# Fused AdaLN conditioning, ternary FFN, GRU scan and top-1 expert FFN as one hand-synchronised five-engine kernel

A Trainium2 kernel in raw Bass, reviewed for correctness before it was run.

## The reference

~~~python
import numpy as np
import jax
import jax.numpy as jnp
def _softmax(x, axis=-1):
    return jax.nn.softmax(x, axis=axis)
def _gelu(x):
    return jax.nn.gelu(x, approximate=True)
def _silu(x):
    return jax.nn.silu(x)
def _sigmoid(x):
    return jax.nn.sigmoid(x)
def _layernorm(x, axis=-1, eps=1e-05):
    m = jnp.mean(x, axis=axis, keepdims=True)
    v = jnp.var(x, axis=axis, keepdims=True)
    return (x - m) / jnp.sqrt(v + eps)
def _scatter_add(tgt, idx, src, axis=0):
    return tgt.at[idx].add(src)
def _segment_sum(src, seg, n):
    return jax.ops.segment_sum(src, seg, n)
kernel_name = 'mk_adaln_ffn_d2_seqx_r8_43008f'
def setup_inputs(seed: int=0):
    np.random.seed(seed)
    _w = jnp.asarray
    def _rec_inputs():
        import jax
        import jax.numpy as jnp
        _rk = jax.random.key(seed)
        x = -0.0003929 + 0.9999 * jax.random.normal(jax.random.fold_in(_rk, 1), (16, 128, 128), jnp.float32)
        _lenS = 128 - jax.random.randint(jax.random.fold_in(_rk, 7), (16,), 0, max(1, 128 // 4) + 1, jnp.int32)
        _lenS2 = 128 - jax.random.randint(jax.random.fold_in(_rk, 8), (16,), 0, max(1, 128 // 4) + 1, jnp.int32)
        fside_Bx1x1024x16_0 = 0.00222621 + 0.99962 * jax.random.normal(jax.random.fold_in(_rk, 11), (16, 1, 128, 16), jnp.float32)
        cond_1024 = -0.00745576 + 0.997402 * jax.random.normal(jax.random.fold_in(_rk, 12), (16, 128), jnp.float32)
        return (x, fside_Bx1x1024x16_0, cond_1024)
    x, fside_Bx1x1024x16_0, cond_1024 = _rec_inputs()
    def _L0_cond_setup():
        import jax, jax.numpy as jnp
        import numpy as np
        B, F_, IN, OUT, R = (32, 64, 128, 128, 16)
        key = jax.random.key(seed)
        ks = jax.random.split(key, 6)
        x = jax.random.normal(ks[0], (B, F_, IN), dtype=jnp.float32)
        u = jax.random.normal(ks[1], (B, 1, OUT, R), dtype=jnp.float32)
        v = jax.random.normal(ks[2], (B, 1, IN, R), dtype=jnp.float32)
        b = jax.random.normal(ks[3], (B, 1, OUT), dtype=jnp.float32)
        lim = 1.0 / np.sqrt(IN)
        W = jax.random.uniform(ks[4], (OUT, IN), minval=-lim, maxval=lim, dtype=jnp.float32)
        fc_bias = jax.random.uniform(ks[5], (OUT,), minval=-lim, maxval=lim, dtype=jnp.float32)
        return {'x': x, 'u': u, 'v': v, 'b': b, 'W': W, 'fc_bias': fc_bias}
    _L0_cond_all = _L0_cond_setup()
    _L0_cond_in = {k: v for k, v in _L0_cond_all.items() if k in ('W', 'fc_bias')}
    del _L0_cond_all
    def _L0_ffn_setup():
        import jax, jax.numpy as jnp
        import numpy as np
        EPS = 1e-05
        def _quantize(W):
            gamma = jnp.mean(jnp.abs(W))
            return jnp.clip(jnp.round(W / (gamma + EPS)), -1.0, 1.0)
        key = jax.random.key(seed)
        k_x, k_w1, k_b1, k_w2, k_b2 = jax.random.split(key, 5)
        n_embd = 128
        d_ff = 4 * n_embd
        B, S = (4, 512)
        bound1 = 1.0 / np.sqrt(n_embd)
        bound2 = 1.0 / np.sqrt(d_ff)
        x = jax.random.normal(k_x, (B, S, n_embd), dtype=jnp.float32)
        W1 = jax.random.uniform(k_w1, (d_ff, n_embd), jnp.float32, -bound1, bound1)
        b1 = jax.random.uniform(k_b1, (d_ff,), jnp.float32, -bound1, bound1)
        W2 = jax.random.uniform(k_w2, (n_embd, d_ff), jnp.float32, -bound2, bound2)
        b2 = jax.random.uniform(k_b2, (n_embd,), jnp.float32, -bound2, bound2)
        return {'x': x, 'W1': W1, 'b1': b1, 'W2': W2, 'b2': b2}
    _L0_ffn_all = _L0_ffn_setup()
    _L0_ffn_in = {k: v for k, v in _L0_ffn_all.items() if k in ('W1', 'b1', 'W2', 'b2')}
    del _L0_ffn_all
    def _L1_cond_setup():
        import jax, jax.numpy as jnp
        import numpy as np
        B, T, C = (64, 64, 128)
        key = jax.random.key(seed)
        ks = jax.random.split(key, 17)
        s_in = 1.0 / np.sqrt(C)
        def lin(kw, kb, fan_in):
            s = 1.0 / np.sqrt(fan_in)
            W = jax.random.uniform(kw, (C, fan_in), jnp.float32, -s, s)
            b = jax.random.uniform(kb, (C,), jnp.float32, -s, s)
            return (W, b)
        Wxz, bxz = lin(ks[0], ks[1], C)
        Whz, bhz = lin(ks[2], ks[3], C)
        Wxr, bxr = lin(ks[4], ks[5], C)
        Whr, bhr = lin(ks[6], ks[7], C)
        Wxh, bxh = lin(ks[8], ks[9], C)
        Whh, bhh = lin(ks[10], ks[11], C)
        Whq, bhq = lin(ks[12], ks[13], C)
        X = jax.random.normal(ks[14], (B, T, C), jnp.float32)
        h0 = jax.random.normal(ks[15], (B, C), jnp.float32)
        return {'X': X, 'h0': h0, 'Wxz': Wxz, 'bxz': bxz, 'Whz': Whz, 'bhz': bhz, 'Wxr': Wxr, 'bxr': bxr, 'Whr': Whr, 'bhr': bhr, 'Wxh': Wxh, 'bxh': bxh, 'Whh': Whh, 'bhh': bhh, 'Whq': Whq, 'bhq': bhq}
    _L1_cond_all = _L1_cond_setup()
    _L1_cond_in = {k: v for k, v in _L1_cond_all.items() if k in ('Wxz', 'bxz', 'Whz', 'bhz', 'Wxr', 'bxr', 'Whr', 'bhr', 'Wxh', 'bxh', 'Whh', 'bhh', 'Whq', 'bhq')}
    del _L1_cond_all
    def _L1_ffn_setup():
        import jax, jax.numpy as jnp
        import numpy as np
        B, K, D = (128, 32, 128)
        E = 32
        H = int(D * 0.25)
        def _rsqrt_uniform(key, shape, d):
            bound = d ** (-0.5)
            return jax.random.uniform(key, shape, jnp.float32, -bound, bound)
        key = jax.random.key(seed)
        ks = jax.random.split(key, 7)
        return {'x': jax.random.normal(ks[0], (B, K, D), jnp.float32), 'router_w': _rsqrt_uniform(ks[1], (E, D), D), 'router_b': _rsqrt_uniform(ks[2], (E,), D), 'weights1': _rsqrt_uniform(ks[3], (E, D, H), H), 'bias1': _rsqrt_uniform(ks[4], (E, H), H), 'weights2': _rsqrt_uniform(ks[5], (E, H, D), D), 'bias2': _rsqrt_uniform(ks[6], (E, D), D)}
    _L1_ffn_all = _L1_ffn_setup()
    _L1_ffn_in = {k: v for k, v in _L1_ffn_all.items() if k in ('router_w', 'router_b', 'weights1', 'bias1', 'weights2', 'bias2')}
    del _L1_ffn_all
    return {'x': x, 'fside_Bx1x1024x16_0': fside_Bx1x1024x16_0, 'cond_1024': cond_1024, 'L0_cond_W': _L0_cond_in['W'], 'L0_cond_fc_bias': _L0_cond_in['fc_bias'], 'L0_ffn_W1': _L0_ffn_in['W1'], 'L0_ffn_b1': _L0_ffn_in['b1'], 'L0_ffn_W2': _L0_ffn_in['W2'], 'L0_ffn_b2': _L0_ffn_in['b2'], 'L1_cond_Wxz': _L1_cond_in['Wxz'], 'L1_cond_bxz': _L1_cond_in['bxz'], 'L1_cond_Whz': _L1_cond_in['Whz'], 'L1_cond_bhz': _L1_cond_in['bhz'], 'L1_cond_Wxr': _L1_cond_in['Wxr'], 'L1_cond_bxr': _L1_cond_in['bxr'], 'L1_cond_Whr': _L1_cond_in['Whr'], 'L1_cond_bhr': _L1_cond_in['bhr'], 'L1_cond_Wxh': _L1_cond_in['Wxh'], 'L1_cond_bxh': _L1_cond_in['bxh'], 'L1_cond_Whh': _L1_cond_in['Whh'], 'L1_cond_bhh': _L1_cond_in['bhh'], 'L1_cond_Whq': _L1_cond_in['Whq'], 'L1_cond_bhq': _L1_cond_in['bhq'], 'L1_ffn_router_w': _L1_ffn_in['router_w'], 'L1_ffn_router_b': _L1_ffn_in['router_b'], 'L1_ffn_weights1': _L1_ffn_in['weights1'], 'L1_ffn_bias1': _L1_ffn_in['bias1'], 'L1_ffn_weights2': _L1_ffn_in['weights2'], 'L1_ffn_bias2': _L1_ffn_in['bias2']}
def reference(x, fside_Bx1x1024x16_0, cond_1024, L0_cond_W, L0_cond_fc_bias, L0_ffn_W1, L0_ffn_b1, L0_ffn_W2, L0_ffn_b2, L1_cond_Wxz, L1_cond_bxz, L1_cond_Whz, L1_cond_bhz, L1_cond_Wxr, L1_cond_bxr, L1_cond_Whr, L1_cond_bhr, L1_cond_Wxh, L1_cond_bxh, L1_cond_Whh, L1_cond_bhh, L1_cond_Whq, L1_cond_bhq, L1_ffn_router_w, L1_ffn_router_b, L1_ffn_weights1, L1_ffn_bias1, L1_ffn_weights2, L1_ffn_bias2):
    import jax
    import jax.numpy as jnp
    def _L0_cond_ref(x, u, v, b, W, fc_bias):
        import jax, jax.numpy as jnp
        import numpy as np
        B, F_, IN, OUT, R = (32, 64, 128, 128, 16)
        inch = x.shape[-1]
        r = v.shape[-1]
        z1 = jnp.einsum('bfi,bir->bfr', x, v[:, 0]) / inch
        z = jnp.einsum('bfr,bor->bfo', z1, u[:, 0]) / r
        y = jnp.einsum('bfi,oi->bfo', x, W) + fc_bias + z + b
        return jax.nn.gelu(y, approximate=False)
    def _L0_ffn_ref(x, W1, b1, W2, b2):
        import jax, jax.numpy as jnp
        import numpy as np
        EPS = 1e-05
        def _quantize(W):
            gamma = jnp.mean(jnp.abs(W))
            return jnp.clip(jnp.round(W / (gamma + EPS)), -1.0, 1.0)
        Wq1 = _quantize(W1)
        Wq2 = _quantize(W2)
        h = jax.nn.relu(jnp.einsum('bsd,fd->bsf', x, Wq1) + b1)
        out = jnp.einsum('bsf,df->bsd', h, Wq2) + b2
        return out
    def _L1_cond_ref(X, h0, Wxz, bxz, Whz, bhz, Wxr, bxr, Whr, bhr, Wxh, bxh, Whh, bhh, Whq, bhq):
        import jax, jax.numpy as jnp
        import numpy as np
        B, T, C = (64, 64, 128)
        Xz = jnp.einsum('btc,hc->tbh', X, Wxz) + bxz
        Xr = jnp.einsum('btc,hc->tbh', X, Wxr) + bxr
        Xh = jnp.einsum('btc,hc->tbh', X, Wxh) + bxh
        def step(H, xs):
            xz, xr, xh = xs
            Z = jax.nn.sigmoid(xz + H @ Whz.T + bhz)
            R = jax.nn.sigmoid(xr + H @ Whr.T + bhr)
            H_tilda = jnp.tanh(xh + R * H @ Whh.T + bhh)
            H_new = Z * H + (1.0 - Z) * H_tilda
            Y = H_new @ Whq.T + bhq
            return (H_new, Y)
        _, Ys = jax.lax.scan(step, h0, (Xz, Xr, Xh))
        return jnp.transpose(Ys, (1, 0, 2))
    def _L1_ffn_ref(x, router_w, router_b, weights1, bias1, weights2, bias2):
        import jax, jax.numpy as jnp
        import numpy as np
        B, K, D = (128, 32, 128)
        E = 32
        H = int(D * 0.25)
        def _rsqrt_uniform(key, shape, d):
            bound = d ** (-0.5)
            return jax.random.uniform(key, shape, jnp.float32, -bound, bound)
        b, k, d = x.shape
        x_flat = x.reshape(-1, d)
        n = x_flat.shape[0]
        logits = x_flat @ router_w.T + router_b
        routed_idx = jnp.argmax(logits, axis=-1)
        def expert_mlp(w1, b1, w2, b2):
            h = jax.nn.relu(x_flat @ w1 + b1)
            return jax.nn.relu(h @ w2 + b2)
        y_all = jax.vmap(expert_mlp)(weights1, bias1, weights2, bias2)
        out_flat = y_all[routed_idx, jnp.arange(n)]
        return out_flat.reshape(b, k, d)
    x = x + _L0_ffn_ref(_L0_cond_ref(x, fside_Bx1x1024x16_0, fside_Bx1x1024x16_0, cond_1024[:, None, :], L0_cond_W, L0_cond_fc_bias), L0_ffn_W1, L0_ffn_b1, L0_ffn_W2, L0_ffn_b2)
    x = x + _L1_ffn_ref(_L1_cond_ref(x, cond_1024, L1_cond_Wxz, L1_cond_bxz, L1_cond_Whz, L1_cond_bhz, L1_cond_Wxr, L1_cond_bxr, L1_cond_Whr, L1_cond_bhr, L1_cond_Wxh, L1_cond_bxh, L1_cond_Whh, L1_cond_bhh, L1_cond_Whq, L1_cond_bhq), L1_ffn_router_w, L1_ffn_router_b, L1_ffn_weights1, L1_ffn_bias1, L1_ffn_weights2, L1_ffn_bias2)
    return x
_drawn_inputs = setup_inputs
def setup_inputs(seed=0):
    import zlib
    import numpy as np
    out = dict(_drawn_inputs(seed))
    spreads = {}
    factors = {'fside_Bx1x1024x16_0': 2.842,
     'L0_ffn_b1': 8.0,
     'L0_ffn_b2': 8.0,
     'L1_cond_Wxz': 8.0,
     'L1_cond_bxz': 8.0,
     'L1_cond_Whz': 8.0,
     'L1_cond_bhz': 8.0,
     'L1_cond_Wxr': 8.0,
     'L1_cond_bxr': 184.841,
     'L1_cond_Whr': 24.315,
     'L1_cond_bhr': 200.0,
     'L1_cond_Wxh': 8.0,
     'L1_cond_bxh': 8.0,
     'L1_cond_Whh': 8.0,
     'L1_cond_bhh': 8.0,
     'L1_cond_Whq': 8.0,
     'L1_cond_bhq': 8.0,
     'L1_ffn_router_w': 8.0,
     'L1_ffn_router_b': 8.0,
     'L1_ffn_weights1': 8.0,
     'L1_ffn_bias1': 54.938,
     'L1_ffn_weights2': 8.0,
     'L1_ffn_bias2': 182.352}
    for name, (base, spread) in spreads.items():
        noise = np.random.default_rng([zlib.crc32(name.encode()), seed]).standard_normal(out[name].shape)
        drawn = base * np.exp(spread * noise) if base else spread * noise
        out[name] = jnp.asarray(drawn.astype(out[name].dtype))
    for name, factor in factors.items():
        out[name] = (out[name] * factor).astype(out[name].dtype)
    return out
~~~

## The kernel

A first version; none has passed the check yet.

The kernel runs both layers in one launch, with channels on partitions and tokens in (time, batch) order. A low-rank-corrected dense layer, exact GELU and a ternary FFN give `x1`. A 128-step GRU then runs in eight unrolled chunks of 16 steps. The next chunk's FFN and gate projections, and the previous chunk's routing and expert work, fill the gaps between GRU steps. The gate biases and `bias2` enter through three-term bf16 splits, and unselected experts are switched off by adding -1e30 before the ReLU.

~~~python
from contextlib import ExitStack
import numpy as np
import concourse.bass as bass
from concourse import mybir
F32 = mybir.dt.float32
BF16 = mybir.dt.bfloat16
U32 = mybir.dt.uint32
ALU = mybir.AluOpType
ACT = mybir.ActivationFunctionType
AX = mybir.AxisListType
B, T, C = 16, 128, 128
R = 16
FF = 4 * C
NF = FF // C
E, HE = 32, 32
NE = E * HE // 128
STEPS = 16
K = T // STEPS
N = STEPS * B
EPS = 1e-5
LOW_RANK_SCALE = 1.0 / (C * R)
OFF = 1e30
V_FC, V_COND, V_B1, V_B2, V_BHQ, V_E1 = 0, 1, 1 + B, 1 + B + NF, 2 + B + NF, 3 + B + NF
NV = V_E1 + NE
WXR, WXZ, WXH, WHR, WHZ, WHH, WHQ = range(7)
GATES = 3
def cols(k, n=N):
    return slice(k * n, (k + 1) * n) if isinstance(k, int) else bass.ds(k * n, n)
def build(nc, xT, vT, early, vectors, ffn, gru, gate_bias, consts, expand, router,
          w1, w2, bias2, outT):
    ctx = ExitStack()
    with ctx:
        def sb(name, shape, dt=F32):
            return ctx.enter_context(nc.sbuf_tensor(name, shape, dt))
        def bank(name):
            return ctx.enter_context(nc.psum_tensor(name, [128, 512], F32))
        def sem(name):
            return ctx.enter_context(nc.semaphore(name))
        x_sb = sb("x_sb", [128, B, T])
        v_sb = sb("v_sb", [R, B, C])
        wt_sb = sb("wt_sb", [128, C])
        vec = sb("vec", [128, NV])
        ffn_sb = sb("ffn_sb", [128, 2, FF])
        gru_sb = sb("gru_sb", [128, 7, C])
        gb_sb = sb("gb_sb", [3, 2, GATES, C])
        const_sb = sb("const_sb", [128, 128 + 96 + 3])
        expand_sb = sb("expand_sb", [E, NE * 128])
        router_sb = sb("router_sb", [128, 2, E])
        w1_sb = sb("w1_sb", [128, NE * 128])
        w2_sb = sb("w2_sb", [128, NE, C])
        b2_sb = sb("b2_sb", [96, C])
        weff = sb("weff", [128, B, C])
        seq_bias = sb("seq_bias", [128, B])
        pre = sb("pre", [128, 2, 4, T])
        g = sb("g", [128, T * B])
        ones = sb("ones", [128, 128])
        ones3 = sb("ones3", [3, N], BF16)
        asum = sb("asum", [128, 2])
        gam = sb("gam", [128, 2])
        thr = sb("thr", [128, 2])
        nthr = sb("nthr", [128, 2])
        below = sb("below", [128, 2, FF])
        wq = sb("wq", [128, 2, FF])
        gsum = sb("gsum", [3, GATES * C])
        gres = sb("gres", [3, 2, GATES * C])
        gpart = sb("gpart", [3, 3, GATES * C], BF16)
        gpick = sb("gpick", [3, 2, GATES * C], BF16)
        gbias3 = sb("gbias3", [3, GATES * C], BF16)
        ident = sb("ident", [128, 128], BF16)
        expand_off = sb("expand_off", [E, NE * 128], BF16)
        b2res = sb("b2res", [96, 2, C])
        b2part = sb("b2part", [96, 3, C], BF16)
        b2pick = sb("b2pick", [96, 2, C], BF16)
        bias2_3 = sb("bias2_3", [96, C], BF16)
        x1 = sb("x1", [128, T * B])
        hid = sb("hid", [128, 4, N])
        hist = sb("hist", [128, 2, N])
        y_sb = sb("y_sb", [128, N])
        lg = sb("lg", [128, 2, E])
        top = sb("top", [128, 2, 8])
        idx = sb("idx", [128, 2, 8], U32)
        pen = sb("pen", [128, 2, 96], BF16)
        penT = sb("penT", [E, N], BF16)
        maskT = sb("maskT", [96, N], BF16)
        res = sb("res", [128, 2, N])
        r_sb = sb("r_sb", [128, 2, B])
        z_sb = sb("z_sb", [128, 2, B])
        cand = sb("cand", [128, 2, B])
        keep = sb("keep", [128, 2, B])
        rh = sb("rh", [128, 2, B])
        zh = sb("zh", [128, 2, B])
        m = sb("m", [128, 2, B])
        R_bank = [bank("R0"), bank("R1")]
        ZH_bank = [bank("ZH0"), bank("ZH1")]
        F_bank = [bank("F0"), bank("F1")]
        O_bank = bank("O")
        L_bank = bank("L")
        maskT_ps = L_bank[:, 320:320 + N // 2].bitcast(BF16)
        x_in = [sem(f"x_in{i}") for i in range(4)]
        v_in, early_in, vec_in, ffn_in, gru_in = (sem(n) for n in
            ("v_in", "early_in", "vec_in", "ffn_in", "gru_in"))
        gb_in, const_in, expand_in, router_in, w1_in, w2_in, b2_in = (sem(n) for n in
            ("gb_in", "const_in", "expand_in", "router_in", "w1_in", "w2_in", "b2_in"))
        ones_set = sem("ones_set")
        vv_mm, weff_made, pre_mm, pre_made, g_made = (sem(n) for n in
            ("vv_mm", "weff_made", "pre_mm", "pre_made", "g_made"))
        bias_made, asum_made, gamma_mm, thr_step, below_made, wq_made = (sem(n) for n in
            ("bias_made", "asum_made", "gamma_mm", "thr_step", "below_made", "wq_made"))
        gb_step, b2_step, ident_made, expand_made = (sem(n) for n in
            ("gb_step", "b2_step", "ident_made", "expand_made"))
        ffn_hid_mm, ffn_relu, ffn_out_mm, x1_made = (sem(n) for n in
            ("ffn_hid_mm", "ffn_relu", "ffn_out_mm", "x1_made"))
        proj_mm = sem("proj_mm")
        whq_mm, y2_made, logit_mm, logits_made, top_made, idx_made, pen_made = (sem(n) for n in
            ("whq_mm", "y2_made", "logit_mm", "logits_made", "top_made", "idx_made", "pen_made"))
        turn_mm, masks_made, exp_hid_mm, exp_relu, exp_out_mm, res_made, out_sent = (sem(n) for n in
            ("turn_mm", "masks_made", "exp_hid_mm", "exp_relu", "exp_out_mm", "res_made", "out_sent"))
        r_mm, z_mm, cand_mm = sem("r_mm"), sem("z_mm"), sem("cand_mm")
        r_made, z_made, cand_made = sem("r_made"), sem("z_made"), sem("cand_made")
        rh_made, zh_made, keep_made, m_made, h_made = (sem(n) for n in
            ("rh_made", "zh_made", "keep_made", "m_made", "h_made"))
        block = ctx.enter_context(nc.Block())
        def hist_col(par, t):
            if t < 0:
                par, t = 1 - par, STEPS - 1
            return hist[:, par, t * B:(t + 1) * B]
        @block.sync
        def _(sp):
            sp.dma_start(v_sb[:], vT).then_inc(v_in, 16)
            for i in range(4):
                sp.dma_start(x_sb[:, 4 * i:4 * i + 4, :], xT[:, 4 * i:4 * i + 4, :]).then_inc(x_in[i], 16)
            sp.dma_start(gb_sb[:], gate_bias).then_inc(gb_in, 16)
            sp.dma_start(const_sb[:], consts).then_inc(const_in, 16)
            sp.dma_start(router_sb[:], router).then_inc(router_in, 16)
            sp.dma_start(w2_sb[:], w2).then_inc(w2_in, 16)
            sp.dma_start(b2_sb[:], bias2).then_inc(b2_in, 16)
            def store(f, par):
                sp.wait_ge(res_made, f + 1)
                sp.dma_start(outT[:, cols(f)], res[:, par, :]).then_inc(out_sent, 16)
                sp.wait_ge(out_sent, 16 * f + 16)
            for f in range(K):
                store(f, f % 2)
        @block.gpsimd
        def _(pool):
            nc.gpsimd.memset(ones[:], 1.0).then_inc(ones_set, 1)
            nc.gpsimd.memset(ones3[:], 1.0).then_inc(ones_set, 1)
        @block.scalar
        def _(act):
            act.dma_start(wt_sb[:], early).then_inc(early_in, 16)
            act.dma_start(vec[:], vectors).then_inc(vec_in, 16)
            act.dma_start(ffn_sb[:], ffn).then_inc(ffn_in, 16)
            act.dma_start(gru_sb[:], gru).then_inc(gru_in, 16)
            act.dma_start(expand_sb[:], expand).then_inc(expand_in, 16)
            act.dma_start(w1_sb[:], w1).then_inc(w1_in, 16)
            def ffn_hidden_relu(n, j):
                act.wait_ge(ffn_hid_mm, n * NF + j + 1)
                nc.scalar.activation(hid[:, j, :], F_bank[j % 2][:, 0:N], ACT.Relu,
                                     bias=vec[:, V_B1 + j:V_B1 + j + 1]).then_inc(ffn_relu, 1)
            def y_evacuate(q):
                act.wait_ge(whq_mm, q + 1)
                nc.scalar.activation(y_sb[:], L_bank[:, 0:N], ACT.Identity,
                                     bias=vec[:, V_BHQ:V_BHQ + 1]).then_inc(y2_made, 1)
            def expert_relu(q, c):
                act.wait_ge(exp_hid_mm, q * NE + c + 1)
                nc.scalar.activation(hid[:, c % 4, :], F_bank[c % 2][:, 0:N], ACT.Relu,
                                     bias=vec[:, V_E1 + c:V_E1 + c + 1]).then_inc(exp_relu, 1)
            for i in range(4):
                act.wait_ge(pre_made, i + 1)
                nc.scalar.activation(g[:].rearrange("p (t b) -> p b t", b=B)[:, 4 * i:4 * i + 4, :],
                                     pre[:, i % 2, :, :], ACT.Gelu).then_inc(g_made, 1)
            for j in range(NF):
                ffn_hidden_relu(0, j)
            def gru_chunk(k, par, experts, ffn):
                for t in range(STEPS):
                    p = t % 2
                    act.wait_ge(r_mm, k * STEPS + t + 1)
                    nc.scalar.activation(r_sb[:, p, :], R_bank[par][:, t * B:(t + 1) * B],
                                         ACT.Sigmoid).then_inc(r_made, 1)
                    act.wait_ge(z_mm, k * STEPS + t + 1)
                    nc.scalar.activation(z_sb[:, p, :], ZH_bank[par][:, t * B:(t + 1) * B],
                                         ACT.Sigmoid).then_inc(z_made, 1)
                    if experts and t == 1:
                        y_evacuate(k - 1)
                    act.wait_ge(cand_mm, k * STEPS + t + 1)
                    nc.scalar.activation(cand[:, p, :], ZH_bank[par][:, N + t * B:N + (t + 1) * B],
                                         ACT.Tanh).then_inc(cand_made, 1)
                    if ffn and t < NF:
                        ffn_hidden_relu(k + 1, t)
                    if experts and 7 <= t < 7 + NE:
                        expert_relu(k - 1, t - 7)
            gru_chunk(0, 0, False, True)
            for k in range(1, K - 1):
                gru_chunk(k, k % 2, True, True)
            gru_chunk(K - 1, (K - 1) % 2, True, False)
            y_evacuate(K - 1)
            for c in range(NE):
                expert_relu(K - 1, c)
        @block.vector
        def _(dve):
            def x1_evacuate(n):
                dve.wait_ge(ffn_out_mm, n + 1)
                nc.vector.scalar_tensor_tensor(
                    out=x1[:, cols(n)].rearrange("p (t b) -> p t b", b=B),
                    in0=O_bank[:, 0:N].rearrange("p (t b) -> p t b", b=B),
                    scalar=vec[:, V_B2:V_B2 + 1],
                    in1=x_sb[:, :, cols(n, STEPS)].rearrange("p b t -> p t b"),
                    op0=ALU.add, op1=ALU.add).then_inc(x1_made, 1)
            def logits(q):
                dve.wait_ge(logit_mm, q + 1)
                nc.vector.tensor_tensor(
                    lg[:], L_bank[:, N:N + 2 * E].rearrange("p (i e) -> p i e", i=2),
                    router_sb[:, 1:2, :].broadcast_to([128, 2, E]), ALU.add).then_inc(logits_made, 1)
            def best_logit(q):
                dve.wait_ge(logits_made, q + 1)
                for i in range(2):
                    nc.vector.max(top[:, i, :], lg[:, i, :]).then_inc(top_made, 1)
            def best_expert(q):
                dve.wait_ge(top_made, 2 * q + 2)
                for i in range(2):
                    nc.vector.max_index(idx[:, i, :], top[:, i, :], lg[:, i, :]).then_inc(idx_made, 1)
            def penalties(q):
                dve.wait_ge(idx_made, 2 * q + 2)
                for i in range(2):
                    nc.vector.tensor_scalar(pen[:, i, :], const_sb[:, 128:224], idx[:, i, 0:1], 1.0,
                                            ALU.is_equal, ALU.subtract).then_inc(pen_made, 1)
            def masks(q):
                dve.wait_ge(turn_mm, q + 1)
                nc.vector.tensor_copy(penT[:], maskT_ps[0:E, :]).then_inc(masks_made, 1)
                nc.vector.tensor_scalar(maskT[:], maskT_ps[0:96, :], 1.0, None, ALU.add).then_inc(masks_made, 1)
            def finish(f, par):
                dve.wait_ge(exp_out_mm, f * NE + NE)
                if not isinstance(f, int) or f >= 2:
                    dve.wait_ge(out_sent, f * 16 - 16)
                nc.vector.scalar_tensor_tensor(out=res[:, par, :], in0=O_bank[:, 0:N], scalar=0.0,
                                               in1=x1[:, cols(f)], op0=ALU.max,
                                               op1=ALU.add).then_inc(res_made, 1)
            dve.wait_ge(vec_in, 16)
            nc.vector.tensor_scalar(seq_bias[:], vec[:, V_COND:V_COND + B], vec[:, V_FC:V_FC + 1], None,
                                    ALU.add).then_inc(bias_made, 1)
            nc.vector.tensor_copy(hist[:, 1, (STEPS - 1) * B:N], vec[:, V_COND:V_COND + B]).then_inc(h_made, 1)
            dve.wait_ge(early_in, 16)
            for i in range(4):
                dve.wait_ge(vv_mm, i + 1)
                nc.vector.scalar_tensor_tensor(
                    out=weff[:, 4 * i:4 * i + 4, :],
                    in0=[F_bank[0], F_bank[1], R_bank[0], R_bank[1]][i][:].rearrange("p (b c) -> p b c", b=4),
                    scalar=LOW_RANK_SCALE,
                    in1=wt_sb[:].rearrange("p (o c) -> p o c", o=1).broadcast_to([128, 4, C]),
                    op0=ALU.mult, op1=ALU.add).then_inc(weff_made, 1)
            dve.wait_ge(ffn_in, 16)
            nc.vector.tensor_reduce(asum[:], ffn_sb[:], AX.X, ALU.add,
                                    apply_absolute_value=True).then_inc(asum_made, 1)
            dve.wait_ge(bias_made, 1)
            for i in range(4):
                dve.wait_ge(pre_mm, i + 1)
                if i >= 2:
                    dve.wait_ge(g_made, i - 1)
                nc.vector.tensor_tensor(
                    pre[:, i % 2, :, :],
                    [ZH_bank[0], ZH_bank[1], O_bank, L_bank][i][:].rearrange("p (b t) -> p b t", b=4),
                    seq_bias[:, 4 * i:4 * i + 4].rearrange("p (b o) -> p b o", o=1).broadcast_to([128, 4, T]),
                    ALU.add).then_inc(pre_made, 1)
                if i == 0:
                    dve.wait_ge(gamma_mm, 1)
                    nc.vector.tensor_scalar(gam[:], F_bank[0][:, 0:2], 1.0 / (FF * C), EPS,
                                            ALU.mult, ALU.add).then_inc(thr_step, 1)
                    dve.wait_ge(thr_step, 1)
                    nc.vector.tensor_scalar(thr[:], gam[:], 0.5, None, ALU.mult).then_inc(thr_step, 1)
                    nc.vector.tensor_scalar(nthr[:], gam[:], -0.5, None, ALU.mult).then_inc(thr_step, 1)
                    dve.wait_ge(thr_step, 3)
                if i < 2:
                    nc.vector.tensor_scalar(below[:, i, :], ffn_sb[:, i, :], nthr[:, i:i + 1], None,
                                            ALU.is_lt).then_inc(below_made, 1)
                else:
                    dve.wait_ge(below_made, i - 1)
                    nc.vector.scalar_tensor_tensor(out=wq[:, i - 2, :], in0=ffn_sb[:, i - 2, :],
                                                   scalar=thr[:, i - 2:i - 1], in1=below[:, i - 2, :],
                                                   op0=ALU.is_gt, op1=ALU.subtract).then_inc(wq_made, 1)
            dve.wait_ge(gb_in, 16)
            dve.wait_ge(const_in, 16)
            flat = gb_sb[:].rearrange("p s g c -> p s (g c)")
            nc.vector.tensor_tensor(gsum[:], flat[:, 0, :], flat[:, 1, :], ALU.add).then_inc(gb_step, 1)
            dve.wait_ge(gb_step, 1)
            nc.vector.tensor_copy(gpart[:, 0, :], gsum[:]).then_inc(gb_step, 1)
            dve.wait_ge(gb_step, 2)
            nc.vector.tensor_tensor(gres[:, 0, :], gsum[:], gpart[:, 0, :], ALU.subtract).then_inc(gb_step, 1)
            dve.wait_ge(gb_step, 3)
            nc.vector.tensor_copy(gpart[:, 1, :], gres[:, 0, :]).then_inc(gb_step, 1)
            dve.wait_ge(gb_step, 4)
            nc.vector.tensor_tensor(gres[:, 1, :], gres[:, 0, :], gpart[:, 1, :], ALU.subtract).then_inc(gb_step, 1)
            dve.wait_ge(gb_step, 5)
            nc.vector.tensor_copy(gpart[:, 2, :], gres[:, 1, :]).then_inc(gb_step, 1)
            pick = const_sb[:, 224:227]
            nc.vector.tensor_scalar(gpick[:, 0, :], gpart[:, 0, :], pick[0:3, 0:1], None, ALU.mult).then_inc(gb_step, 1)
            dve.wait_ge(gb_step, 7)
            nc.vector.scalar_tensor_tensor(out=gpick[:, 1, :], in0=gpart[:, 1, :], scalar=pick[0:3, 1:2],
                                           in1=gpick[:, 0, :], op0=ALU.mult, op1=ALU.add).then_inc(gb_step, 1)
            dve.wait_ge(gb_step, 8)
            nc.vector.scalar_tensor_tensor(out=gbias3[:], in0=gpart[:, 2, :], scalar=pick[0:3, 2:3],
                                           in1=gpick[:, 1, :], op0=ALU.mult, op1=ALU.add).then_inc(gb_step, 1)
            x1_evacuate(0)
            def router_constants(t):
                if t == 1:
                    nc.vector.tensor_copy(ident[:], const_sb[:, 0:128]).then_inc(ident_made, 1)
                if t == 2:
                    dve.wait_ge(expand_in, 16)
                    nc.vector.tensor_scalar(expand_off[:], expand_sb[:], OFF, None, ALU.mult).then_inc(expand_made, 1)
                if t == 6:
                    dve.wait_ge(b2_in, 16)
                    nc.vector.tensor_copy(b2part[:, 0, :], b2_sb[:]).then_inc(b2_step, 1)
                if t == 7:
                    dve.wait_ge(b2_step, 1)
                    nc.vector.tensor_tensor(b2res[:, 0, :], b2_sb[:], b2part[:, 0, :], ALU.subtract).then_inc(b2_step, 1)
                if t == 8:
                    dve.wait_ge(b2_step, 2)
                    nc.vector.tensor_copy(b2part[:, 1, :], b2res[:, 0, :]).then_inc(b2_step, 1)
                if t == 9:
                    dve.wait_ge(b2_step, 3)
                    nc.vector.tensor_tensor(b2res[:, 1, :], b2res[:, 0, :], b2part[:, 1, :], ALU.subtract).then_inc(b2_step, 1)
                if t == 10:
                    dve.wait_ge(b2_step, 4)
                    nc.vector.tensor_copy(b2part[:, 2, :], b2res[:, 1, :]).then_inc(b2_step, 1)
                if t == 11:
                    dve.wait_ge(b2_step, 5)
                    for i in range(3):
                        rows = slice(32 * i, 32 * i + 32)
                        nc.vector.tensor_copy(bias2_3[rows, :], b2part[rows, i, :]).then_inc(b2_step, 1)
            def gru_chunk(k, par, first, experts, ffn, fin):
                for t in range(STEPS):
                    p, q = t % 2, (t + 1) % 2
                    h_old, h_new = hist_col(par, t - 1), hist_col(par, t)
                    step = k * STEPS + t
                    dve.wait_ge(h_made, step + 1)
                    dve.wait_ge(r_made, step + 1)
                    nc.vector.tensor_tensor(rh[:, p, :], r_sb[:, p, :], h_old, ALU.mult).then_inc(rh_made, 1)
                    dve.wait_ge(z_made, step + 1)
                    nc.vector.tensor_tensor(zh[:, q, :], z_sb[:, p, :], h_old, ALU.mult).then_inc(zh_made, 1)
                    nc.vector.tensor_scalar(keep[:, p, :], z_sb[:, p, :], -1.0, 1.0,
                                            ALU.mult, ALU.add).then_inc(keep_made, 1)
                    dve.wait_ge(keep_made, step + 1)
                    dve.wait_ge(cand_made, step + 1)
                    nc.vector.tensor_tensor(m[:, q, :], keep[:, p, :], cand[:, p, :], ALU.mult).then_inc(m_made, 1)
                    dve.wait_ge(m_made, step + 1)
                    nc.vector.tensor_tensor(h_new, zh[:, q, :], m[:, q, :], ALU.add).then_inc(h_made, 1)
                    if first:
                        router_constants(t)
                    if fin and t == 0:
                        finish(k - 2, par)
                    if experts:
                        if t == 2:
                            logits(k - 1)
                        if t == 3:
                            best_logit(k - 1)
                        if t == 4:
                            best_expert(k - 1)
                        if t == 5:
                            penalties(k - 1)
                        if t == 6:
                            masks(k - 1)
                    if ffn and t == 5:
                        x1_evacuate(k + 1)
            dve.wait_ge(router_in, 16)
            gru_chunk(0, 0, True, False, True, False)
            gru_chunk(1, 1, False, True, True, False)
            for k in range(2, K - 1):
                gru_chunk(k, k % 2, False, True, True, True)
            gru_chunk(K - 1, (K - 1) % 2, False, True, False, True)
            finish(K - 2, K % 2)
            logits(K - 1)
            best_logit(K - 1)
            best_expert(K - 1)
            penalties(K - 1)
            masks(K - 1)
            finish(K - 1, (K - 1) % 2)
        @block.tensor
        def _(pe):
            mm = nc.tensor.matmul
            def ffn_hidden(n, j):
                if j >= 2:
                    pe.wait_ge(ffn_relu, n * NF + j - 1)
                mm(F_bank[j % 2][:, 0:N], wq[:, 0, j * 128:(j + 1) * 128], g[:, cols(n)],
                   start=True, stop=True).then_inc(ffn_hid_mm, 1)
            def ffn_out(n, j):
                pe.wait_ge(ffn_relu, n * NF + j + 1)
                i = mm(O_bank[:, 0:N], wq[:, 1, j * 128:(j + 1) * 128], hid[:, j, :],
                       start=(j == 0), stop=(j == NF - 1))
                if j == NF - 1:
                    i.then_inc(ffn_out_mm, 1)
            def project(n, par, gate):
                out = [R_bank[par][:, 0:N], ZH_bank[par][:, 0:N], ZH_bank[par][:, N:2 * N]][gate]
                if gate == 0:
                    pe.wait_ge(x1_made, n + 1)
                mm(out, gbias3[:, gate * C:(gate + 1) * C], ones3[:], start=(gate < 2), stop=False,
                   skip_group_check=True)
                mm(out, gru_sb[:, WXR + gate, :], x1[:, cols(n)], start=False, stop=False,
                   skip_group_check=True)
            def whq(q, par):
                mm(L_bank[:, 0:N], gru_sb[:, WHQ, :], hist[:, par, :], start=True, stop=True).then_inc(whq_mm, 1)
            def router_logits(q):
                pe.wait_ge(y2_made, q + 1)
                for i in range(2):
                    ins = mm(L_bank[:, N + i * E:N + (i + 1) * E], y_sb[:, i * 128:(i + 1) * 128],
                             router_sb[:, 0, :], start=True, stop=True)
                ins.then_inc(logit_mm, 1)
            def turn_masks(q):
                pe.wait_ge(pen_made, 2 * q + 2)
                for i in range(2):
                    ins = nc.tensor.transpose(maskT_ps[0:96, i * 128:(i + 1) * 128], pen[:, i, :], ident[:])
                ins.then_inc(turn_mm, 1)
            def expert_hidden(q, c):
                if c == 0:
                    pe.wait_ge(masks_made, 2 * q + 2)
                if c >= 2:
                    pe.wait_ge(exp_relu, q * NE + c - 1)
                mm(F_bank[c % 2][:, 0:N], expand_off[:, c * 128:(c + 1) * 128], penT[:], start=True, stop=False)
                mm(F_bank[c % 2][:, 0:N], w1_sb[:, c * 128:(c + 1) * 128], y_sb[:],
                   start=False, stop=True).then_inc(exp_hid_mm, 1)
            def expert_out(q, c):
                pe.wait_ge(exp_relu, q * NE + c + 1)
                if c == 0:
                    mm(O_bank[:, 0:N], bias2_3[:], maskT[:], start=True, stop=False)
                mm(O_bank[:, 0:N], w2_sb[:, c, :], hid[:, c % 4, :],
                   start=False, stop=(c == NE - 1)).then_inc(exp_out_mm, 1)
            pe.wait_ge(v_in, 16)
            for i in range(4):
                for b in range(4 * i, 4 * i + 4):
                    ins = mm([F_bank[0], F_bank[1], R_bank[0], R_bank[1]][i][:, (b % 4) * C:(b % 4 + 1) * C],
                             v_sb[:, b, :], v_sb[:, b, :], start=True, stop=True)
                ins.then_inc(vv_mm, 1)
            for i in range(4):
                pe.wait_ge(weff_made, i + 1)
                pe.wait_ge(x_in[i], 16)
                for b in range(4 * i, 4 * i + 4):
                    ins = mm([ZH_bank[0], ZH_bank[1], O_bank, L_bank][i][:, (b % 4) * T:(b % 4 + 1) * T],
                             weff[:, b, :], x_sb[:, b, :], start=True, stop=True)
                ins.then_inc(pre_mm, 1)
                if i == 0:
                    pe.wait_ge(asum_made, 1)
                    pe.wait_ge(ones_set, 2)
                    mm(F_bank[0][:, 0:2], ones[:], asum[:], start=True, stop=True).then_inc(gamma_mm, 1)
            pe.wait_ge(g_made, 4)
            pe.wait_ge(wq_made, 2)
            pe.wait_ge(gru_in, 16)
            ffn_hidden(0, 0)
            ffn_hidden(0, 1)
            ffn_out(0, 0)
            ffn_hidden(0, 2)
            ffn_out(0, 1)
            ffn_hidden(0, 3)
            ffn_out(0, 2)
            ffn_out(0, 3)
            pe.wait_ge(gb_step, 9)
            for gate in range(GATES):
                project(0, 0, gate)
            def gru_chunk(k, par, first, experts, ffn, fin):
                for t in range(STEPS):
                    q = t % 2
                    step = k * STEPS + t
                    at = slice(t * B, (t + 1) * B)
                    h_old = hist_col(par, t - 1)
                    if first and t == 0:
                        pe.wait_ge(h_made, 1)
                        mm(R_bank[par][:, at], gru_sb[:, WHR, :], h_old, start=False, stop=True,
                           skip_group_check=True).then_inc(r_mm, 1)
                    else:
                        pe.wait_ge(zh_made, step)
                        mm(R_bank[par][:, at], gru_sb[:, WHR, :], zh[:, q, :], start=False, stop=False,
                           skip_group_check=True)
                        pe.wait_ge(m_made, step)
                        mm(R_bank[par][:, at], gru_sb[:, WHR, :], m[:, q, :], start=False, stop=True,
                           skip_group_check=True).then_inc(r_mm, 1)
                    pe.wait_ge(h_made, step + 1)
                    mm(ZH_bank[par][:, at], gru_sb[:, WHZ, :], h_old, start=False, stop=True,
                       skip_group_check=True).then_inc(z_mm, 1)
                    if ffn and t < NF:
                        ffn_hidden(k + 1, t)
                    if ffn and t == 5:
                        ffn_out(k + 1, 3)
                    if experts and t == 6:
                        turn_masks(k - 1)
                    if experts and 7 <= t < 7 + NE:
                        expert_hidden(k - 1, t - 7)
                    if ffn and t == 15:
                        project(k + 1, 1 - par, 2)
                    pe.wait_ge(z_made, step + 1)
                    pe.wait_ge(rh_made, step + 1)
                    mm(ZH_bank[par][:, N + t * B:N + (t + 1) * B], gru_sb[:, WHH, :], rh[:, q, :],
                       start=False, stop=True, skip_group_check=True).then_inc(cand_mm, 1)
                    if experts and t == 0:
                        whq(k - 1, 1 - par)
                    if experts and t == 1:
                        router_logits(k - 1)
                    if fin and t == 2:
                        pe.wait_ge(res_made, k - 1)
                    if ffn and 2 <= t < 5:
                        ffn_out(k + 1, t - 2)
                    if ffn and t == 6:
                        project(k + 1, 1 - par, 0)
                    if ffn and t == 7:
                        project(k + 1, 1 - par, 1)
                    if experts and 8 <= t < 8 + NE:
                        expert_out(k - 1, t - 8)
            gru_chunk(0, 0, True, False, True, False)
            for s, n in ((router_in, 16), (ident_made, 1), (expand_made, 1), (w1_in, 16), (w2_in, 16), (b2_step, 8)):
                pe.wait_ge(s, n)
            gru_chunk(1, 1, False, True, True, False)
            for k in range(2, K - 1):
                gru_chunk(k, k % 2, False, True, True, True)
            gru_chunk(K - 1, (K - 1) % 2, False, True, False, True)
            pe.wait_ge(h_made, K * STEPS + 1)
            whq(K - 1, (K - 1) % 2)
            router_logits(K - 1)
            turn_masks(K - 1)
            expert_hidden(K - 1, 0)
            expert_hidden(K - 1, 1)
            pe.wait_ge(res_made, K - 1)
            for c in range(NE):
                expert_out(K - 1, c)
                if c + 2 < NE:
                    expert_hidden(K - 1, c + 2)
def kernel(x, fside_Bx1x1024x16_0, cond_1024, L0_cond_W, L0_cond_fc_bias, L0_ffn_W1, L0_ffn_b1,
           L0_ffn_W2, L0_ffn_b2, L1_cond_Wxz, L1_cond_bxz, L1_cond_Whz, L1_cond_bhz, L1_cond_Wxr,
           L1_cond_bxr, L1_cond_Whr, L1_cond_bhr, L1_cond_Wxh, L1_cond_bxh, L1_cond_Whh, L1_cond_bhh,
           L1_cond_Whq, L1_cond_bhq, L1_ffn_router_w, L1_ffn_router_b, L1_ffn_weights1,
           L1_ffn_bias1, L1_ffn_weights2, L1_ffn_bias2):
    import concourse.bacc as bacc
    from concourse.bass_utils import run_bass_kernel_spmd
    a = np.asarray
    f32 = np.float32
    rows = [a(L0_cond_fc_bias)[None], a(cond_1024), a(L0_ffn_b1).reshape(NF, 128), a(L0_ffn_b2)[None],
            a(L1_cond_bhq)[None], a(L1_ffn_bias1).reshape(NE, 128)]
    arrays = {
        "xT": a(x).transpose(2, 0, 1),
        "vT": a(fside_Bx1x1024x16_0)[:, 0].transpose(2, 0, 1),
        "early": a(L0_cond_W).T,
        "vectors": np.concatenate(rows, 0).T,
        "ffn": np.stack([a(L0_ffn_W1).T, a(L0_ffn_W2).T.reshape(NF, 128, C).transpose(1, 0, 2).reshape(128, FF)], 1),
        "gru": np.stack([a(w).T for w in (L1_cond_Wxr, L1_cond_Wxz, L1_cond_Wxh, L1_cond_Whr,
                                          L1_cond_Whz, L1_cond_Whh, L1_cond_Whq)], 1),
        "gate_bias": np.stack([np.stack([np.stack([a(L1_cond_bxr), a(L1_cond_bxz), a(L1_cond_bxh)]),
                                         np.stack([a(L1_cond_bhr), a(L1_cond_bhz), a(L1_cond_bhh)])])] * 3),
        "consts": np.concatenate([np.eye(128, dtype=f32), np.tile(np.arange(E, dtype=f32), (128, 3)),
                                  np.eye(128, 3, dtype=f32)], 1),
        "expand": np.repeat(np.eye(E, dtype=f32), HE, axis=1),
        "router": np.stack([a(L1_ffn_router_w).T, np.stack([a(L1_ffn_router_b)] * 128)], 1),
        "w1": a(L1_ffn_weights1).transpose(1, 0, 2).reshape(C, E * HE),
        "w2": a(L1_ffn_weights2).reshape(NE, 128, C).transpose(1, 0, 2),
        "bias2": np.concatenate([a(L1_ffn_bias2)] * 3, 0),
    }
    arrays = {n: np.ascontiguousarray(v) for n, v in arrays.items()}
    nc = bacc.Bacc("TRN2", target_bir_lowering=False, num_devices=1)
    args = [nc.dram_tensor(n, v.shape, mybir.dt.from_np(v.dtype), kind="ExternalInput").ap()
            for n, v in arrays.items()]
    out = nc.dram_tensor("outT", (C, T * B), F32, kind="ExternalOutput").ap()
    build(nc, *args, out)
    r = run_bass_kernel_spmd(nc, [arrays], core_ids=[0])
    return np.ascontiguousarray(a(r.results[0]["outT"]).reshape(C, T, B).transpose(2, 1, 0))
~~~

## The check

The check is the build for the chip, then a run in the instruction-level simulator with its race detector on. The run must end, and the outputs must be finite and agree with the reference within bounds. The ways it can end:

A. it passes
B. a data race: two accesses to the same memory (SBUF, PSUM or DRAM) that nothing orders, a PSUM bank conflict among them
C. a semaphore race: a wait that different increments can meet, or an increment or clear that is not ordered with a wait and can change what the wait sees
D. deadlock or hang: instructions wait on each other for ever, whether the build finds the cycle, the simulator stops, or the run times out
E. NaN or inf turns up in an output or on the way
F. wrong values: finite, but they differ from the reference by more than the check allows
G. a read of memory that was never written or still holds another tile's data, or an access out of bounds
H. the build refuses the kernel: no space, an operand or instruction that the hardware rules do not allow, or a check of the builder such as low-precision accumulation
I. the chip stops the program with an error

## The review, before the run

**GRU recurrence.** This is the tightest loop.
- `R_bank[par]`: the first matmul of step t waits `zh_made >= step`. DVE makes that `zh` only after `r_made` and `z_made` of step t-1, so ACT has finished with the bank.
- `ZH_bank[par]`: the Z matmul waits `h_made >= step + 1`, which follows `cand_made`. The candidate matmul waits `z_made >= step + 1`. PE and ACT therefore never meet in that bank.
- DVE writes `zh`/`m` slot `(t+1)%2` and PE reads `t%2` one step later. With 16 steps the parity carries over chunks.
- `h_new` does not wait on `zh_made`, but it waits on the later `keep_made` and `m_made` of the same in-order engine.
- `h_made` starts at 1 from the `cond` copy, and every wait uses that offset.

**PSUM accumulation.** This place deserves the least trust. Candidate projections use `start=(gate < 2)`, so gate 2 never clears bits. The Trainium skill's PSUM page says a starting matmul clears written-bits over the whole 2 KiB bank. Gate 1's start therefore clears the H half too. Gate 1 runs at t=7 and gate 2 at t=15, with no other write to `ZH_bank[1 - par]` between them. Gate 2's bias matmul overwrites and the x matmul adds.

**Shared banks.**
- `O_bank`: `finish(k-2)` reads at t=0 and PE waits `res_made >= k-1` at t=2. `x1_evacuate(k+1)` reads at t=5 and PE waits `x1_made` at t=6. `expert_out` starts at t=8. The tail waits `res_made >= K-1`.
- `F_bank`: reuse at j>=2 or c>=2 waits on the ReLU two back. For the first two, the preceding output matmuls already waited on the last ReLUs.
- `L_bank`: whq, y, logits, transposes and masks are chained by `y2_made`, `pen_made` and `masks_made`. The bf16 view covers fp32 columns 320–447, clear of the logits at 256–319.
- There are eight banks in all.

**SBUF reuse.** `hid[c%4]` is rewritten only after `exp_hid_mm` of matmul c, which PE issues after `expert_out(c-4)`. `y_sb` is safe by PE order. `res` waits `out_sent >= 16f-16`, and SP keeps only one store in flight, so that value means store f-2.

**Counts.** `gb_step` reaches 9, `b2_step` 8 and `thr_step` 3, as waited. `pen_made`, `masks_made`, `top_made` and `idx_made` advance by 2 per chunk. `exp_*` counters advance by 8 and `ffn_hid_mm` by 4. Chunk flags agree across PE, ACT and DVE.

**Deadlock.** At t=6 PE waits for penalties DVE did at t=5. At t=7 it waits for masks whose transposes it issued before the t=6 candidate. At t=1 ACT waits for the whq issued at t=0. No cycle was found.

**Loads.** DVE never waits `x_in`, but `pre_mm` carries it. ACT never waits `vec_in`, but `pre_made` carries it. Other inputs are waited on directly.

**Layouts and operands.** `vec` has 31 columns matching the offsets. W2, w1, w2, expand and bias2 layouts match their contractions. Matmul operand dtypes agree in pairs. The uint32 `idx` used as a pointer scalar beside an immediate is allowed by the skill's DVE scalar-operand page. SBUF use is near 103 KiB per partition.

**Numerics.** Wq is `(w > thr) - (w < -thr)` with thr = 0.5(gamma+eps), matching round and clip. Selected experts get exactly 0 and the others -1e30, which is finite. Ternary FFN weights make `x1` about 100, so gate pre-activations are in the hundreds. Most gates saturate and rounding error contracts over the steps. A routing flip needs a near tie, which is a small risk over 2048 tokens.

**Residual risk.** What remains is a builder rule on an operand or call form, a near-tied argmax, or stricter same-engine ordering in the detector.

A 74%, B 6%, C 2%, D 2%, E 2%, F 6%, G 2%, H 5%, I 1%.

Forecast: A

## The result

The version passed the check.

## Why

The run shows that the build, the race detector and the value bounds were all met. Only this version was run, so the reasons below come from reading the code, and the slips named are not run.

**Shared written-bits in `ZH_bank`.** The Z half and the candidate half of one bank hold two open accumulation groups. The Trainium skill's PSUM page says a starting matmul clears written-bits over the whole 2 KiB bank of the quadrants it writes. The code uses `start=(gate < 2)`, so of the gate projections only gate 1 clears this bank, and gate 1 always comes before gate 2: at t=7 against t=15 in the loop, and in loop order in the prologue. Gate 2's bias matmul finds clear bits and overwrites; its x matmul adds. Every later GRU matmul has `start=False`. Had gate 2 started too, gate 1's bits would be gone and the Z matmuls would overwrite the projected gate instead of adding to it. No memory hazard would arise, only wrong values.

**PE and ACT in the same bank.** The Z matmul waits `pe.wait_ge(h_made, step + 1)`. DVE makes that increment after `dve.wait_ge(cand_made, ...)` of the step before, so the tanh read has ended. The candidate matmul waits `pe.wait_ge(z_made, step + 1)`, so the sigmoid read has ended. In `R_bank`, `pe.wait_ge(zh_made, step)` follows DVE's waits on `r_made` and `z_made` of the earlier step. A wait one lower on `h_made` would let the Z matmul read the `hist` column while DVE may still be writing it; the tanh read would still be covered, after the first step, by the earlier `pe.wait_ge(m_made, step)`.

**The offset of `h_made`.** The copy of `cond` into `hist` gives the first increment, so step s needs `step + 1`. Both engines use that offset, and the tail's `K * STEPS + 1` is the final total of 129.

**Same-engine reads on DVE.** `h_new` reads `zh` without waiting on `zh_made`. It does wait on `keep_made` and `m_made`, which come from later instructions of the same in-order engine. The detector accepted this.

**`O_bank` with three users.** `finish(k - 2, par)` reads at t=0, and PE waits `pe.wait_ge(res_made, k - 1)` at t=2 before `ffn_out` writes. `x1_evacuate` reads at t=5, and gate 0's `x1_made` wait at t=6 comes before `expert_out` at t=8. The `res_made` wait states this order directly; PE's `rh_made` wait at t=2 is met by a DVE instruction issued after `finish`, so it already implies the order if DVE completes in order.

**`hid` and `F_bank`.** `expert_out(c-4)` is issued at t=c+4 and `expert_hidden(c)` at t=c+7, so the ReLU into `hid[c % 4]` follows the matmul that read the slot. `exp_relu` guards the bank two experts back.

**Output slots.** `finish` for f>=2 waits `out_sent` at 16(f-1). SP waits for each store before it issues the next, so that value names store f-2 and cannot be met by increments of a later one.

**Numbers.** The second-layer weights of unselected experts are reached only after -1e30 and a ReLU, so they give exact zeros. `bias2_3` holds three bf16 parts in three row blocks, picked by a three-fold mask.

The pass does not settle how wide the numeric margin is, nor how close any of the 2048 router decisions came to a tie.

## On a chip

By the skill's ScalarE page, activation functions are table fits with per-function error budgets; nothing shown says whether the simulator reproduces those errors, so the steep GRU gates and the argmax could behave differently on a chip. The ordering rests on semaphores attached to the producing instructions and on program order within an engine, but no chip run and no timing are shown.

## The review in hindsight

The forecast was right. The deciding step was the work on `start=(gate < 2)`: it placed gate 1 at t=7 and gate 2 at t=15, saw that no other write to `ZH_bank[1 - par]` falls between them, and concluded that gate 2's bias matmul overwrites and its x matmul adds. It did not say that a start on gate 2 would have broken the Z half. The bank-by-bank pairing of readers and writers with named waits closed the race suspicions.

Two gaps remain. "Most gates saturate and rounding error contracts over the steps" rested on two rough magnitudes; the input factors of 24.315 on `L1_cond_Whr` and 200 on `L1_cond_bhr` scale up the R gate's hidden weights and bias, and no contraction rate was worked out. The pass is in line with the claim but does not prove it.

The prologue was hardly traced. The eight banks are used once each for `vv_mm` and `pre_mm`, `pre[:, i % 2]` is guarded by `dve.wait_ge(g_made, i - 1)`, and `F_bank[0]` is used again for `gamma_mm` only after `weff_made`. The layout of `weff` was also left unsaid: the reference passes the same side tensor as u and v, so the low-rank product is symmetric, and of the two terms summed in `weff` only `L0_cond_W` needs transposing. All of this could be read from the code.

## What to carry to other kernels

When two accumulation groups share a PSUM bank and quadrants, find every starting matmul on that bank and order them in time: a start issued while the other group is open clears that group's bits, so on a chip its next matmul overwrites its sum with no error. For each bank with several users, write down each reader and the wait that the next writer makes on it, and check the semaphore's starting offset. An intermediate count of a DMA semaphore shared by a stream of stores does not name a given store while several are in flight; check that the issuer waits for each store before it issues the next.
